# A change to a kernel

A Trainium2 kernel in raw Bass. Each change is traced through the code before it is run; then its result is given, and at the end why.

## The inputs

The reference program's inputs, by name, type and shape:

~~~text
x: float32 [4, 1024, 256]
ctx_1024: float32 [4, 64, 256]
g_xattn: float32 [1]
g_ffn: float32 [1]
L0_xattn_Wq: float32 [256, 256]
L0_xattn_Wk: float32 [256, 256]
L0_xattn_Wv: float32 [256, 256]
L0_xattn_gru_wih: float32 [768, 256]
L0_xattn_gru_whh: float32 [768, 256]
L0_xattn_gru_bih: float32 [768]
L0_xattn_gru_bhh: float32 [768]
L0_xattn_slot_norm_w: float32 [256]
L0_xattn_input_norm_w: float32 [256]
L0_ffn_gate_w: float32 [16, 256]
L0_ffn_up_w: float32 [16, 1024, 256]
L0_ffn_up_b: float32 [16, 1024]
L0_ffn_gw: float32 [16, 1024, 256]
L0_ffn_gb: float32 [16, 1024]
L0_ffn_down_w: float32 [16, 256, 1024]
L0_ffn_down_b: float32 [16, 256]
L0_ffn_sh_gate_w: float32 [512, 256]
L0_ffn_sh_up_w: float32 [512, 256]
L0_ffn_sh_down_w: float32 [256, 512]
~~~

## The kernel

This version passes the check below. Parts that the changes do not touch are left out, as marked.

~~~python
import concourse.bass as bass
from concourse import mybir
from contextlib import ExitStack
F32 = mybir.dt.float32
F32R = mybir.dt.float32r
F16 = mybir.dt.float16
I32 = mybir.dt.int32
U32 = mybir.dt.uint32
ALU = mybir.AluOpType
ACT = mybir.ActivationFunctionType
AX = mybir.AxisListType.X
P = 128
GROUP = 512
# ... lines 14 to 16 left out
    def __init__(self, eng, sem, done=0):
        self.eng, self.sem, self.n = eng, sem, done
# ... lines 19 to 33 left out
def flamingo_kernel(nc, x, ctx_tok, tanh_in, wq, wk_t, wv_t, wih_t, whh_t, vectors, gate_t,
                    w_expert, gate_b, up_b, down_b, w_shared, out):
    T, D = x.shape
    M = ctx_tok.shape[0]
    B = 4
    MB = M // B
    KC = D // P
    G = T // GROUP
    PAIRS = B // 2
    GPP = G // PAIRS
    ITERS = 3
    SCALE = float(D) ** -0.5
    RMS_EPS, LN_EPS, ATTN_EPS = 1e-6, 1e-5, 1e-6
    assert KC == 2 and MB == 64 and T // B == 2 * GROUP and GPP == 4
    with ExitStack() as whole:
# ... lines 49 to 54 left out
        def sem(name):
            return whole.enter_context(nc.semaphore(name))
# ... lines 57 to 61 left out
        slots = ssb("slots", [P, KC, T])
        slots_hi = ssb("slots_hi", [P, KC, T], F32R)
        slots_lo = ssb("slots_lo", [P, KC, T], F32R)
        attention = ExitStack()
# ... lines 66 to 72 stand in the diff
        square = asb("square", [P, 2, KC, GROUP])
        ones_half = asb("ones_half", [P, 2, P])
        half_mask = asb("half_mask", [P, P])
        ones_col = asb("ones_col", [P, 1])
        attn_eps = asb("attn_eps", [P, 1])
        half_b_rz = asb("half_b_rz", [P, 4])
        b_xn = asb("b_xn", [P, 2])
        half_b_hn = asb("half_b_hn", [P, 2])
        ssq = aps("ssq", [P, 512])
        s_hi = sem("s_hi")
        s_lo = sem("s_lo")
# ... lines 84 to 89 stand in the diff
                pe.wait_ge(*wait_read)
            for blk in range(BLK):
                col = (pair * GPP + g4) * BLK + blk
                last = nc.tensor.matmul(ssq[:, col:col + 1], square[:, g4 % 2, 0, blk * P:(blk + 1) * P],
# ... lines 94 to 104 left out
        G1 = GPP
# ... lines 106 to 115 left out
        def first_low(dve, g):
            sl = slice(g * GROUP, (g + 1) * GROUP)
            dve.wait_ge(s_hi, g + 1)
            nc.vector.tensor_tensor(slots_lo[:, :, sl], slots[:, :, sl], slots_hi[:, :, sl].bitcast(F32),
                                    ALU.subtract).then_inc(s_lo, 1)
        with ExitStack() as setup:
# ... lines 122 to 126 left out
            wk_sb = lsb("wk_sb", [P, KC, D])
            wv_sb = lsb("wv_sb", [P, KC, D])
            wih_sb = lsb("wih_sb", [P, KC, 3 * D])
            whh_sb = lsb("whh_sb", [P, KC, 3 * D])
# ... lines 131 to 137 left out
            vw_f = lsb("vw_f", [P, PAIRS, 3 * D])
# ... lines 139 to 146 left out
            W = 3 * D // 2
# ... lines 148 to 155 left out
            t_pn = sem("t_pn")
            w_pn = sem("w_pn")
            m_w = sem("m_w")
# ... lines 159 to 164 stand in the diff
            def _(sp):
                sp.dma_start(ctx_sb[:, :, :], ctx_tok.rearrange("(t p) d -> p t d", p=P)).then_inc(l_ctx, 16)
                sp.dma_start(wk_sb[:, :, :], wk_t.rearrange("(k p) n -> p k n", p=P)).then_inc(l_wk, 16)
                sp.dma_start(xs[:, 0:BLK, :], xv[0]).then_inc(l_x[0], 16)
                sp.dma_start(wv_sb[:, :, :], wv_t.rearrange("(k p) n -> p k n", p=P)).then_inc(l_wv, 16)
                sp.dma_start(wq_sb[:, :, :], wq.rearrange("(k p) n -> p k n", p=P)).then_inc(l_wq, 16)
# ... lines 171 to 176 stand in the diff
                for g in range(1, G1, 2):
                    act.dma_start(xs[:, g * BLK:(g + 1) * BLK, :], xv[g]).then_inc(l_x[g], 16)
                act.dma_start(whh_sb[:, :, :], whh_t.rearrange("(k p) n -> p k n", p=P)).then_inc(l_whh, 16)
# ... lines 180 to 184 left out
                nc.scalar.activation(whh_hi[:, :, :], whh_sb[:, :, :], ACT.Copy).then_inc(a_whi, 1)
                for i, dst in enumerate((kp_t, vp_t)):
                    act.wait_ge(m_w, i + 1)
                    nc.scalar.activation(dst[:, :, :], bank[:, 1 + i, :], ACT.Copy).then_inc(e_w, 1)
# ... lines 189 to 192 left out
                for k in range(KC):
                    last = nc.scalar.activation(kq_f[:, k, :], bank[:, 0, k * M:(k + 1) * M], ACT.Copy,
# ... lines 195 to 198 left out
                for b in range(B):
                    lo = (b % 2) * MB
                    nc.scalar.activation(kq_hi[:, :, b, lo:lo + MB], kq_f[:, :, b * MB:(b + 1) * MB],
                                         ACT.Copy).then_inc(a_whi, 1)
                for n in range(2 * PAIRS):
                    act.wait_ge(m_w, 4 + n)
# ... lines 205 to 211 stand in the diff
                    nc.scalar.activation(slots_hi[:, :, sl], slots[:, :, sl], ACT.Copy).then_inc(s_hi, 1)
                    if g >= 2:
                        act.wait_ge(s_ss, g - 1)
                    nc.scalar.activation(square[:, g % 2, :, :], slots[:, :, sl], ACT.Square).then_inc(s_sqk, 1)
            @block.gpsimd
            def _(pool):
# ... lines 218 to 225 left out
                nc.gpsimd.memset(ones_half[:, 0, 0:MB], 1.0).then_inc(c_pool, 1)
                nc.gpsimd.memset(ones_half[:, 1, MB:P], 1.0).then_inc(c_pool, 1)
                nc.gpsimd.memset(half_mask[0:MB, 0:MB], 1.0).then_inc(c_pool, 1)
# ... lines 229 to 231 left out
                nc.gpsimd.memset(half_mask[MB:P, MB:P], 1.0).then_inc(c_pool, 1)
                pool.wait_ge(c_pool, 12)
                pool.wait_ge(a_whi, 1)
                nc.gpsimd.tensor_tensor(whh_lo[:, :, :], whh_sb[:, :, :], whh_hi[:, :, :].bitcast(F32),
                                        ALU.subtract).then_inc(p_wlo, 1)
                for b in range(B):
                    lo = (b % 2) * MB
                    pool.wait_ge(a_whi, 2 + b)
                    nc.gpsimd.tensor_tensor(kq_lo[:, :, b, lo:lo + MB], kq_f[:, :, b * MB:(b + 1) * MB],
                                            kq_hi[:, :, b, lo:lo + MB].bitcast(F32), ALU.subtract).then_inc(p_wlo, 1)
# ... lines 242 to 251 stand in the diff
                pe.wait_ge(v0, V_PN)
                for t in range(M // P):
# ... lines 254 to 258 left out
                for w, (l, n) in enumerate(((wk_sb, l_wk), (wv_sb, l_wv))):
# ... lines 260 to 273 left out
                for n in range(2 * PAIRS):
# ... lines 275 to 288 left out
            def _(dve):
# ... lines 290 to 311 left out
                def normalise(g):
                    for t in range(g * BLK, (g + 1) * BLK):
                        nc.vector.tensor_scalar(xs[:, t, :], xs[:, t, :], mv[:, t, 0:1], rstd[:, t:t + 1],
                                                ALU.subtract, ALU.mult).then_inc(n_x, 1)
# ... lines 316 to 322 left out
                for g in range(G1):
                    dve.wait_ge(t_x, g + 1)
                    sl = slice(g * GROUP, (g + 1) * GROUP)
                    nc.vector.tensor_copy(slots[:, :, sl], turn[:, g % 2, :, :]).then_inc(s_s0, 1)
# ... lines 327 to 332 stand in the diff
            tz = lsb("tz", [P, KC, GROUP])
            hb = lsb("hb", [P, KC, GROUP])
            nn = lsb("nn", [P, KC, GROUP])
            pre = lsb("pre", [P, GROUP])
            dif = lsb("dif", [P, GROUP])
# ... lines 338 to 345 stand in the diff
            rms = lsb("rms", [P, GPP * BLK])
            rms_t = lsb("rms_t", [P, GPP * BLK])
# ... lines 348 to 358 left out
            gate_r, gate_z, gate_h, gate_x = (gate_banks[:, i, :] for i in range(4))
            rms_b = lps("rms_b", [P, GROUP])
            score = lps("score", [P, 2, GROUP])
            m_r, m_z, m_h, m_x = (sem(f"m_{n}") for n in "rzhx")
            a_r, a_z, a_h, a_n = (sem(f"a_{n}") for n in "rzhn")
            v_q = sem("v_q")
            v_pre, v_dif, v_mix, v_new = (sem(f"v_{n}") for n in ("pre", "dif", "mix", "new"))
# ... lines 366 to 368 left out
            m_score, m_rms, m_csum = sem("m_score"), sem("m_rms"), sem("m_csum")
            a_rms, a_csum = sem("a_rms"), sem("a_csum")
# ... lines 371 to 376 stand in the diff
            n_x1 = sem("n_x1")
            def x_tile(g):
                return (tr, tz, hb, nn)[g - G1][:, :, :].rearrange("p k (b d) -> p (k b) d", d=D)
            def turn_banks1(g):
                return gate_banks[:, g % 2 * KC:(g % 2 + 1) * KC, :]
            UNITS = 2 * G
            def tokens(pair, g4):
                g = pair * GPP + g4
                return slice(g * GROUP, (g + 1) * GROUP)
            block = loop.enter_context(nc.Block())
            @block.sync
# ... lines 388 to 399 stand in the diff
                        pe.wait_ge(s_lo, it * G + pair * GPP + g4 + 1)
                    def from_slots(out, f, stop):
                        n = 0
                        for k in range(KC):
                            for w, s in ((whh_hi, slots_hi), (whh_hi, slots_lo), (whh_lo, slots_hi)):
                                n += 1
                                last = nc.tensor.matmul(out[:, :], w[:, k, f * P:(f + 1) * P], s[:, k, sl],
# ... lines 407 to 431 stand in the diff
                            for k in range(KC):
                                for w, x_ in ((kq_hi, slots_hi), (kq_hi, slots_lo), (kq_lo, slots_hi)):
                                    n += 1
                                    last = nc.tensor.matmul(score[:, h, :], w[:, k, 2 * pair + b, :], x_[:, k, sl],
                                                            start=(n == 1), stop=(n == 6 * KC))
                        last.then_inc(m_score, 1)
# ... lines 438 to 447 left out
                def column_sums(s):
                    pe.wait_ge(v_rsum, s + 1)
                    for h in range(2):
                        nc.tensor.matmul(score[:, h, :], rsum[:, :], expo[:, h * GROUP:(h + 1) * GROUP],
                                         start=True, stop=True).then_inc(m_csum, 1)
                def half_iteration(it, pair, softmax, more):
                    s = 2 * it + pair + 1
                    first_run = G * it + GPP * pair + G
                    gru_unit(it, pair, 0, 0)
# ... lines 457 to 465 stand in the diff
                    gru_unit(it, pair, 1, 1)
                    if softmax:
                        spread_rms(s, 1)
                    if more:
                        sum_squares(pe, first_run, pair, 0, (v_ms, s + 1))
                    gru_unit(it, pair, 2, 0)
                    gru_unit(it, pair, 2, 1)
                    if softmax:
                        column_sums(s)
                    if more:
                        sum_squares(pe, first_run + 1, pair, 1, (v_ms, s + 1))
                    gru_unit(it, pair, 3, 0)
                    gru_unit(it, pair, 3, 1)
                    if more:
                        sum_squares(pe, first_run + 2, pair, 2, (v_ms, s + 1))
                def turn_first(g):
                    pe.wait_ge(n_x1, g - G1 + 1)
                    if g >= G1 + 2:
                        pe.wait_ge(s_s0, g - 1)
# ... lines 485 to 491 stand in the diff
                for g in range(G1, G):
                    turn_first(g)
# ... lines 494 to 496 left out
                with pe.Fori(0, ITERS - 1) as it:
                    half_iteration(it, 0, True, True)
                    half_iteration(it, 1, True, True)
                half_iteration(ITERS - 1, 0, True, False)
                half_iteration(ITERS - 1, 1, False, False)
            @block.scalar
            def _(act):
                def gru_unit(it, pair, g4, c, meanwhile=None):
                    u = it * UNITS + (pair * GPP + g4) * 2 + c
                    act.wait_ge(v_q, u + 2)
                    act.wait_ge(m_r, u + 1)
                    nc.scalar.activation(tr[:, c, :], gate_r[:, :], ACT.Tanh, bias=half_b_rz[:, c:c + 1],
                                         scale=0.5).then_inc(a_r, 1)
                    act.wait_ge(m_z, u + 1)
                    nc.scalar.activation(tz[:, c, :], gate_z[:, :], ACT.Tanh, bias=half_b_rz[:, 2 + c:3 + c],
                                         scale=0.5).then_inc(a_z, 1)
                    act.wait_ge(m_h, u + 1)
                    nc.scalar.activation(hb[:, c, :], gate_h[:, :], ACT.Identity, bias=half_b_hn[:, c:c + 1],
                                         scale=0.5).then_inc(a_h, 1)
                    if meanwhile is not None:
                        meanwhile()
# ... lines 518 to 524 stand in the diff
                    act.wait_ge(m_rms, 2 * s + h + 1)
                    nc.scalar.activation(rms_c[:, h, :], rms_b[:, :], ACT.Copy).then_inc(a_rms, 1)
                def exponentials(s):
                    act.wait_ge(v_neg, s + 1)
                    nc.scalar.activation(expo[:, :], expo[:, :], ACT.Exp, bias=neg_top[:, :],
                                         accum_out=den[:, :]).then_inc(a_exp, 1)
                def copy_csum(s):
                    for h in range(2):
                        act.wait_ge(m_csum, 2 * s + h + 1)
                        nc.scalar.activation(csum_c[:, h, :], score[:, h, :], ACT.Identity,
                                             bias=attn_eps[:, :]).then_inc(a_csum, 1)
# ... lines 536 to 547 stand in the diff
                    if softmax:
                        copy_rms(s, 0)
                    gru_unit(it, pair, 1, 1)
                    if softmax:
                        copy_rms(s, 1)
                    gru_unit(it, pair, 2, 0, high(pair, 1))
                    if softmax:
                        exponentials(s)
                    gru_unit(it, pair, 2, 1)
                    if softmax:
                        copy_csum(s)
                    gru_unit(it, pair, 3, 0, high(pair, 2))
# ... lines 560 to 567 stand in the diff
                    act.wait_ge(v_sh1, 1)
                    for b in range(BLK):
                        t = (g - G1) * BLK + b
# ... lines 571 to 573 left out
                def first_slots(g):
                    sl = slice(g * GROUP, (g + 1) * GROUP)
                    act.wait_ge(t_x, g + 1)
                    nc.scalar.activation(slots[:, :, sl], turn_banks1(g), ACT.Copy).then_inc(s_s0, 1)
# ... lines 578 to 590 left out
                with act.Fori(0, ITERS - 1) as it:
                    half_iteration(it, 0, True)
                    half_iteration(it, 1, True)
                half_iteration(ITERS - 1, 0, True, more=False)
                half_iteration(ITERS - 1, 1, False, more=False)
            @block.vector
            def _(dve):
                def gru_unit(it, pair, g4, c, meanwhile=None):
                    u = it * UNITS + (pair * GPP + g4) * 2 + c
                    sl = tokens(pair, g4)
                    dve.wait_ge(a_r, u + 2)
                    dve.wait_ge(a_h, u + 2)
                    nc.vector.scalar_tensor_tensor(pre[:, :], tr[:, c, :], 1.0, hb[:, c, :], ALU.add,
                                                   ALU.mult).then_inc(v_q, 1)
                    dve.wait_ge(v_q, u + 3)
                    dve.wait_ge(m_x, u + 1)
                    nc.vector.tensor_tensor(pre[:, :], pre[:, :], gate_x[:, :], ALU.add).then_inc(v_pre, 1)
                    if meanwhile is not None:
                        meanwhile()
                    dve.wait_ge(a_n, u + 1)
                    nc.vector.tensor_tensor(dif[:, :], slots[:, c, sl], nn[:, c, :], ALU.subtract).then_inc(v_dif, 1)
                    dve.wait_ge(v_dif, u + 1)
                    dve.wait_ge(a_z, u + 2)
                    nc.vector.scalar_tensor_tensor(dif[:, :], tz[:, c, :], 1.0, dif[:, :], ALU.add,
                                                   ALU.mult).then_inc(v_mix, 1)
                    dve.wait_ge(v_mix, u + 1)
                    nc.vector.scalar_tensor_tensor(slots[:, c, sl], dif[:, :], 0.5, nn[:, c, :], ALU.mult,
                                                   ALU.add).then_inc(v_new, 1)
                def token_rms(s, pair):
                    dve.wait_ge(s_ss, GPP * (s + 1))
                    cols = slice(pair * GPP * BLK, (pair + 1) * GPP * BLK)
                    nc.vector.tensor_scalar(ms[:, :], ssq[:, cols], 1.0 / D, RMS_EPS, ALU.mult,
# ... lines 623 to 631 left out
                    w = GPP * BLK
# ... lines 633 to 636 left out
                def scale_scores(s, h):
                    dve.wait_ge(m_score, 2 * s + h + 1)
                    dve.wait_ge(a_rms, 2 * s + h + 1)
                    nc.vector.tensor_tensor(expo[:, h * GROUP:(h + 1) * GROUP], score[:, h, :], rms_c[:, h, :],
                                            ALU.mult).then_inc(v_mul, 1)
                def maximum(s):
                    dve.wait_ge(v_mul, 2 * s + 2)
                    nc.vector.reduce_max(top[:, :], expo[:, :], AX).then_inc(v_top, 1)
                    dve.wait_ge(v_top, s + 1)
                    nc.vector.tensor_scalar(neg_top[:, :], top[:, :], -1.0, None, ALU.mult).then_inc(v_neg, 1)
                def token_sum(s):
                    dve.wait_ge(a_exp, s + 1)
                    nc.vector.reciprocal(rden[:, :], den[:, :]).then_inc(v_rden, 1)
                    dve.wait_ge(v_rden, s + 1)
# ... lines 651 to 667 stand in the diff
                    gru_unit(it, pair, 0, 1, lambda: attention_lo(s - 1, pair, 1))
                    if softmax:
                        token_rms(s, 1 - pair)
                    gru_unit(it, pair, 1, 0)
                    if softmax:
                        scale_scores(s, 0)
                    gru_unit(it, pair, 1, 1)
                    if softmax:
                        scale_scores(s, 1)
                        maximum(s)
                    gru_unit(it, pair, 2, 0)
                    if softmax:
# ... lines 680 to 693 stand in the diff
                    dve.wait_ge(l_x1[g - G1], 16)
                    for b in range(BLK):
                        ln.add(nc.vector.bn_stats(stats1[:, (g - G1) * BLK + b, :], x_tile(g)[:, b, :]))
# ... lines 697 to 700 left out
                token_sum(0)
                ln.wait()
# ... lines 703 to 717 stand in the diff
                    half_iteration(it, 1, True)
                half_iteration(ITERS - 1, 0, True)
                half_iteration(ITERS - 1, 1, False)
            @block.gpsimd
            def _(pool):
                def multiply(g):
                    sl = slice(g * GROUP, (g + 1) * GROUP)
                    nc.gpsimd.tensor_tensor(square[:, g % 2, :, :], slots[:, :, sl], slots[:, :, sl],
# ... lines 726 to 730 left out
                    pool.wait_ge(s_sqk, g + 1)
                    add_squares(pool, g)
# ... lines 733 to 739 stand in the diff
                        pool.wait_ge(s_sqk, run + 1)
                        add_squares(pool, g)
                        pool.wait_ge(s_hi, run + 1)
                        nc.gpsimd.tensor_tensor(slots_lo[:, :, sl], slots[:, :, sl], slots_hi[:, :, sl].bitcast(F32),
                                                ALU.subtract).then_inc(s_lo, 1)
# ... lines 745 to 753 left out
        ROW = D + E
# ... lines 755 to 760 left out
        rows = nc.dram_tensor("token_rows", (T, ROW), F32, kind="Internal").ap()
        ids = nc.dram_tensor("token_ids", (E, CAP), U32, kind="Internal").ap()
        xrows = x.rearrange("(g b p) (k q) -> g p k b q", b=BLK, p=P, k=KC)
        hrows = rows[:, 0:D].rearrange("(g b p) (k q) -> g p k b q", b=BLK, p=P, k=KC)
# ... lines 765 to 772 left out
        with ExitStack() as dense:
# ... lines 774 to 777 left out
            before = lsb("before", [P, P])
# ... lines 779 to 849 left out
            def _(sp):
                def load_x(g):
                    if g >= 2:
                        sp.wait_ge(v_x1, g - 1)
# ... lines 854 to 856 left out
                def store_h(g):
                    sp.wait_ge(a_norm, g + 1)
# ... lines 859 to 863 left out
                sp.dma_start(gw_f[:, :, :], gate_t.rearrange("(k p) e -> p k e", p=P)).then_inc(l_gw, 16)
                sp.dma_start(raw[:, 0:FS, :], w_shared).then_inc(l_sh, 16)
# ... lines 866 to 872 left out
                sp.wait_ge(a_sh, 1)
                sp.wait_ge(p_sh, FS)
                sp.dma_start(raw[:, 0:HALF_F, :], w_expert[0, :, 0:HALF_F, :]).then_inc(l_w[0], 16)
                sp.wait_ge(a_score, 1)
# ... lines 877 to 880 left out
                def store_y(g):
                    sp.wait_ge(p_y, g + 1)
# ... lines 883 to 886 left out
                sp.wait_ge(m_ids, 1)
                sp.dma_start(raw[:, HALF_F:FE, :], w_expert[0, :, HALF_F:FE, :]).then_inc(l_w[1], 16)
                store_y(G - 1)
                sp.wait_ge(w_y, 16 * G + 1)
                sp.wait_ge(w_score, 16 * BLK)
                for i in range(2):
                    sp.wait_ge(w_rows[i], 16 * KC * G // 2)
# ... lines 894 to 898 left out
            def _(pool):
# ... lines 900 to 916 left out
                for g in range(G - 2):
                    if g >= 2:
                        f = g - 2
                        pool.wait_ge(a_sh, 1)
                        nc.gpsimd.tensor_tensor(sh_lo[:, f, :], raw[:, f, :], sh_hi[:, f, :].bitcast(F32),
                                                ALU.subtract).then_inc(p_sh, 1)
                    sl = slice(g * GROUP, (g + 1) * GROUP)
                    pool.wait_ge(a_hf, g + 1)
                    pool.wait_ge(a_hh, g + 1)
                    nc.gpsimd.tensor_tensor(slots_lo[:, :, sl], h_f[g % 2][:, :, :],
                                            slots_hi[:, :, sl].bitcast(F32), ALU.subtract).then_inc(h_lo, 1)
                def hidden_lo(n, f):
                    pool.wait_ge(a_hid, n + 3)
                    nc.gpsimd.tensor_tensor(hid_lo[:, f % FS, :], hid[:, f % 2, :], hid_hi[:, f % FS, :].bitcast(F32),
                                            ALU.subtract).then_inc(p_lo, 1)
# ... lines 932 to 934 left out
                pool.sem_inc(p_lo, 2)
# ... lines 936 to 958 left out
            def _(pe):
# ... lines 960 to 979 left out
                def router(g):
                    pe.wait_ge(h_lo, g + 1)
                    sl = slice(g * GROUP, (g + 1) * GROUP)
# ... lines 983 to 990 left out
                def into_hidden(n, g, f, between=None):
                    sl = bass.ds(g * GROUP, GROUP)
                    for bank, s_m, s_v, c in ((f % 2, m_g, a_silu, 0), (2 + f % 2, m_u, v_hid, 2)):
                        pe.wait_ge(s_v, n + 1)
                        m = 0
                        for k in range(KC):
                            if c == 2 and k == 1 and between is not None:
                                between()
                            cols = slice((c + k) * P, (c + k + 1) * P)
# ... lines 1000 to 1038 left out
                pe.sem_inc(m_dn, FS)
# ... lines 1040 to 1082 left out
            def _(act):
# ... lines 1084 to 1094 left out
                def copy_h(g):
                    act.wait_ge(t_h, g + 1)
                    sl = slice(g * GROUP, (g + 1) * GROUP)
                    if g < G - 2:
                        if g >= 2:
                            act.wait_ge(h_lo, g - 1)
                        nc.scalar.activation(h_f[g % 2][:, :, :], wide[:, 2:4, :], ACT.Copy).then_inc(a_hf, 1)
                    nc.scalar.activation(slots_hi[:, :, sl], wide[:, 2:4, :], ACT.Copy).then_inc(a_hh, 1)
                def hidden(n, f):
# ... lines 1104 to 1108 left out
                    nc.scalar.activation(hid_hi[:, f % FS, :], hid[:, f % 2, :], ACT.Copy).then_inc(a_hid, 1)
# ... lines 1110 to 1124 left out
                nc.scalar.activation(sh_hi[:, :, :], raw[:, 0:FS, :], ACT.Copy).then_inc(a_sh, 1)
# ... lines 1126 to 1134 left out
                act.sem_inc(a_silu, 2)
                act.sem_inc(a_hid, 2)
                act.sem_inc(a_y, 1)
                act.sem_inc(w_y, 1)
                hidden(0, 0)
                act.wait_ge(t_score, 1)
                nc.scalar.activation(score_t[:, :], logit[:, :], ACT.Copy).then_inc(a_score, 1)
# ... lines 1142 to 1162 left out
            def _(dve):
                st = Steps(dve, v2)
                def layer_norm(q):
                    for g in (2 * q, 2 * q + 1):
                        sl = slice(g * GROUP, (g + 1) * GROUP)
# ... lines 1168 to 1192 left out
                nc.vector.tensor_tensor(gw_lo[:, :, P - E:P], gw_f[:, :, :], gw_hi[:, :, P - E:P].bitcast(F32),
                                        ALU.subtract).then_inc(v_gw, 1)
# ... lines 1195 to 1197 left out
                for g in (G - 2, G - 1):
                    sl = slice(g * GROUP, (g + 1) * GROUP)
                    dve.wait_ge(a_hh, g + 1)
                    nc.vector.tensor_tensor(slots_lo[:, :, sl], wide[:, 2:4, :], slots_hi[:, :, sl].bitcast(F32),
                                            ALU.subtract).then_inc(h_lo, 1)
# ... lines 1203 to 1208 left out
                dve.sem_inc(v_hid, 2)
# ... lines 1210 to 1249 left out
                dve.sem_inc(v_tot, 1)
# ... lines 1251 to 1259 left out
                dve.sem_inc(v_tot, 1)
# ... lines 1261 to 1300 left out
        with ExitStack() as experts:
# ... lines 1302 to 1331 left out
            def _(sp):
                sp.dma_start(b_gate[:, :, :], gate_b).then_inc(l_b, 16)
                sp.dma_start(b_up[:, :, :], up_b).then_inc(l_b, 16)
                sp.dma_start(b_down[:, :, :], down_b.rearrange("(a e) d -> a e d", a=1).to_broadcast([P, E, D]))\
                    .then_inc(l_b, 16)
                with sp.Fori(0, E - 1) as e:
                    for h in range(2):
                        sp.wait_ge(a_w, e * FE + (h + 1) * HALF_F)
                        sp.wait_ge(v_w, e * FE + (h + 1) * HALF_F)
# ... lines 1341 to 1344 left out
            def _(pool):
                def gather(e):
# ... lines 1347 to 1349 left out
                    pool.sem_inc(p_step, 1)
# ... lines 1351 to 1353 left out
                def turn_of(e, more):
                    pool.wait_ge(g_in_, 16 * BLK * (e + 1))
                    pool.sem_inc(p_step, 1)
                    nc.gpsimd.tensor_copy(idx_out[:, :], idx_in[:, :]).then_inc(p_out, 1)
                    if more:
# ... lines 1359 to 1361 left out
                        pool.sem_inc(p_step, 1)
# ... lines 1363 to 1365 left out
                    pool.sem_inc(p_step, 1)
# ... lines 1367 to 1370 left out
                    pool.sem_inc(p_sums, 1)
                pool.sem_inc(p_sums, 1)
# ... lines 1373 to 1376 left out
            def _(pe):
# ... lines 1378 to 1420 left out
                pe.sem_inc(k_dn, FE)
# ... lines 1422 to 1426 left out
            def _(act):
                def split(e, f):
# ... lines 1429 to 1431 left out
                    nc.scalar.activation(w_hi[:, f, :], raw[:, f, :], ACT.Copy).then_inc(a_w, 1)
                def rows_hi(e):
                    act.wait_ge(t_xt, e + 1)
                    nc.scalar.activation(xt_hi[:, :, :], exps[:, :, :], ACT.Copy).then_inc(a_xt, 1)
                def expert(e, more):
                    for f in range(FE):
# ... lines 1438 to 1449 left out
                        nc.scalar.activation(eh_hi[:, f % RING, :], ehid[:, f % 2, :], ACT.Copy).then_inc(k_hi, 1)
                    if more:
                        rows_hi(e + 1)
                act.sem_inc(k_silu, 2)
                act.sem_inc(k_hi, 2)
# ... lines 1455 to 1464 left out
            def _(dve):
                def split(e, f):
                    dve.wait_ge(a_w, e * FE + f + 1)
                    nc.vector.tensor_tensor(w_lo[:, f, :], raw[:, f, :], w_hi[:, f, :].bitcast(F32),
                                            ALU.subtract).then_inc(v_w, 1)
                def rows_lo(e):
                    dve.wait_ge(a_xt, e + 1)
                    nc.vector.tensor_tensor(xt_lo[:, :, :], exps[:, :, :], xt_hi[:, :, :].bitcast(F32),
                                            ALU.subtract).then_inc(v_xt, 1)
# ... lines 1474 to 1490 left out
                def expert(e, more):
                    for f in range(FE):
# ... lines 1493 to 1504 left out
                        nc.vector.tensor_tensor(eh_lo[:, f % RING, :], ehid[:, f % 2, :],
                                                eh_hi[:, f % RING, :].bitcast(F32), ALU.subtract).then_inc(k_lo, 1)
# ... lines 1507 to 1511 left out
                dve.sem_inc(k_out, 1)
                dve.sem_inc(k_hid, 2)
# ... lines 1514 to 1572 left out
~~~

## The check

Each version is built for the chip and then run in the instruction-level simulator with its race detector on. The run must end, and the outputs must be finite and agree with the reference within bounds. A version can fail by a data race, a semaphore race, a deadlock, NaN or inf, wrong values, a read of memory that it has not written, or a refusal by the build. The simulator fills memory that was never written with NaN and refuses most reads of bytes that still belong to an earlier tile.

## Change 1, to the kernel above

~~~diff
--- before.py
+++ after.py
@@ -66,7 +66,7 @@
         asb, aps = tensors(attention)
         whh_hi = asb("whh_hi", [P, KC, 3 * D], F32R)
         whh_lo = asb("whh_lo", [P, KC, 3 * D], F32R)
-        vw_hi = asb("vw_hi", [P, PAIRS, 3 * D], F32R)
+        vw_hi = asb("vw_hi", [P, PAIRS, 2, 3 * D], F32R)
         vw_lo = asb("vw_lo", [P, PAIRS, 3 * D], F32R)
         kq_hi = asb("kq_hi", [P, KC, B, P], F32R)
         kq_lo = asb("kq_lo", [P, KC, B, P], F32R)
@@ -84,6 +84,8 @@
         s_sqk = sem("s_sqk")
         s_sq = sem("s_sq")
         s_ss = sem("s_ss")
+        def rows_of(b):
+            return slice(b * MB, (b + 1) * MB)
         def sum_squares(pe, run, pair, g4, wait_read=None):
             pe.wait_ge(s_sq, run + 1)
             if wait_read is not None:
@@ -159,6 +161,8 @@
             e_w = sem("e_w")
             a_whi = sem("a_whi")
             p_wlo = sem("p_wlo")
+            v_wlo = sem("v_wlo")
+            d_vw = sem("d_vw")
             n_x = sem("n_x")
             block = setup.enter_context(nc.Block())
             @block.sync
@@ -171,6 +175,10 @@
                 sp.dma_start(xs[:, 2 * BLK:3 * BLK, :], xv[2]).then_inc(l_x[2], 16)
                 sp.dma_start(wih_sb[:, :, :], wih_t.rearrange("(k p) n -> p k n", p=P)).then_inc(l_wih, 16)
                 sp.dma_start(g_in[:, :], tanh_in.rearrange("(a n) -> a n", a=1).to_broadcast([P, 2])).then_inc(l_g, 16)
+                sp.wait_ge(a_whi, 1 + B + 2)
+                for b in range(2):
+                    sp.dma_start(vw_hi[rows_of(1 - b), :, b, :].bitcast(F32), vw_hi[rows_of(b), :, b, :].bitcast(F32)).then_inc(d_vw, 16)
+                sp.wait_ge(d_vw, 32)
             @block.scalar
             def _(act):
                 act.dma_start(vecs[:, :], vectors).then_inc(l_vec, 16)
@@ -205,7 +213,8 @@
                     nc.scalar.activation(vw_f[:, n // 2, (n % 2) * W:(n % 2 + 1) * W], bank[:, vw_bank[n], 0:W],
                                          ACT.Copy).then_inc(e_w, 1)
                 act.wait_ge(e_w, 3 + 2 * PAIRS)
-                nc.scalar.activation(vw_hi[:, :, :], vw_f[:, :, :], ACT.Copy).then_inc(a_whi, 1)
+                for b in range(2):
+                    nc.scalar.activation(vw_hi[rows_of(b), :, b, :], vw_f[rows_of(b), :, :], ACT.Copy).then_inc(a_whi, 1)
                 for g in range(G1):
                     act.wait_ge(s_s0, g + 1)
                     sl = slice(g * GROUP, (g + 1) * GROUP)
@@ -242,10 +251,6 @@
                 for g in range(G1):
                     pool.wait_ge(s_sqk, g + 1)
                     add_squares(pool, g)
-                    if g == 0:
-                        pool.wait_ge(a_whi, 2 + B)
-                        nc.gpsimd.tensor_tensor(vw_lo[:, :, :], vw_f[:, :, :], vw_hi[:, :, :].bitcast(F32),
-                                                ALU.subtract).then_inc(p_wlo, 1)
             @block.tensor
             def _(pe):
                 pe.wait_ge(c_pool, 12)
@@ -327,6 +332,11 @@
                     if g + 2 < G1:
                         normalise(g + 2)
                     first_low(dve, g)
+                    if g < 2:
+                        b = g
+                        dve.wait_ge(a_whi, 1 + B + b + 1)
+                        nc.vector.tensor_tensor(vw_lo[rows_of(b), :, :], vw_f[rows_of(b), :, :],
+                                                vw_hi[rows_of(b), :, b, :].bitcast(F32), ALU.subtract).then_inc(v_wlo, 1)
         with ExitStack() as loop:
             lsb, lps = tensors(loop)
             tr = lsb("tr", [P, KC, GROUP])
@@ -338,8 +348,8 @@
             expo = lsb("expo", [P, 2 * GROUP])
             rms_c = lsb("rms_c", [P, 2, GROUP])
             csum_c = lsb("csum_c", [P, 2, GROUP])
-            attn_hi = lsb("attn_hi", [P, PAIRS, 2 * GROUP], F32R)
-            attn_lo = lsb("attn_lo", [P, PAIRS, 2 * GROUP], F32R)
+            attn = lsb("attn", [P, PAIRS, 2, 2 * GROUP], F32R)
+            attn_lo = lsb("attn_lo", [P, GROUP], F32R)
             diag = lsb("diag", [P, GPP * BLK, P])
             rsum = lsb("rsum", [P, P])
             ms = lsb("ms", [P, GPP * BLK])
@@ -371,6 +381,7 @@
             v_mul, v_top, v_neg, a_exp, v_rden, v_rsum = (sem(n) for n in
                                                           ("v_mul", "v_top", "v_neg", "a_exp", "v_rden", "v_rsum"))
             v_rec, v_attn, a_attn, v_alo = sem("v_rec"), sem("v_attn"), sem("a_attn"), sem("v_alo")
+            d_alo = sem("d_alo")
             l_x1 = [sem(f"loaded_x{g}") for g in range(G1, G)]
             v_ln1 = sem("v_ln1")
             v_sh1 = sem("v_sh1")
@@ -388,12 +399,22 @@
             def _(sp):
                 for g in range(G1, G):
                     sp.dma_start(x_tile(g), xv[g]).then_inc(l_x1[g - G1], 16)
+                def move_low(s, pair, h):
+                    sp.wait_ge(v_alo, 2 * s + h + 1)
+                    for b in range(2):
+                        sp.dma_start(attn[rows_of(1 - b), pair, b, h * GROUP:(h + 1) * GROUP].bitcast(F32),
+                                     attn_lo[rows_of(b), :].bitcast(F32)).then_inc(d_alo, 16)
+                with sp.Fori(0, ITERS) as it:
+                    for pair in range(PAIRS):
+                        for h in range(2):
+                            move_low(2 * it + pair, pair, h)
+                sp.wait_ge(d_alo, 32 * 2 * PAIRS * ITERS)
             @block.tensor
             def _(pe):
                 def gru_unit(it, pair, g4, c):
                     u = it * UNITS + (pair * GPP + g4) * 2 + c
                     sl = tokens(pair, g4)
-                    rows = slice((g4 // 2) * MB, (g4 // 2 + 1) * MB)
+                    b = g4 // 2
                     half = slice((g4 % 2) * GROUP, (g4 % 2 + 1) * GROUP)
                     if c == 0:
                         pe.wait_ge(s_hi, it * G + pair * GPP + g4 + 1)
@@ -407,25 +428,39 @@
                                                         start=(n == 1), stop=(stop and n == 3 * KC))
                         return last
                     def from_attention(out, f, start):
-                        for n, (w, a) in enumerate(((vw_hi, attn_hi), (vw_hi, attn_lo), (vw_lo, attn_hi))):
-                            last = nc.tensor.matmul(out[:, :], w[rows, pair, f * P:(f + 1) * P],
-                                                    a[rows, pair, half], start=(start and n == 0), stop=(n == 2))
-                        return last
+                        cols = slice(f * P, (f + 1) * P)
+                        nc.tensor.matmul(out[:, :], vw_hi[:, pair, b, cols], attn[:, pair, b, half],
+                                         start=start, stop=False)
+                        return nc.tensor.matmul(out[:, :], vw_lo[rows_of(b), pair, cols], attn[rows_of(b), pair, b, half],
+                                                start=False, stop=True)
+                    def wait_attention():
+                        pe.wait_ge(a_attn, 4 * it + 2 * pair + g4 % 2 + 1)
+                        pe.wait_ge(d_alo, 32 * (4 * it + 2 * pair + g4 % 2 + 1))
                     pe.wait_ge(a_r, u + 1)
                     from_slots(gate_r, c, False)
-                    if c == 0:
-                        pe.wait_ge(a_attn, 4 * it + 2 * pair + g4 % 2 + 1)
-                        pe.wait_ge(v_alo, 4 * it + 2 * pair + g4 % 2 + 1)
-                    from_attention(gate_r, c, False).then_inc(m_r, 1)
-                    pe.wait_ge(a_z, u + 1)
-                    from_slots(gate_z, 2 + c, False)
-                    from_attention(gate_z, 2 + c, False).then_inc(m_z, 1)
-                    pe.wait_ge(a_h, u + 1)
-                    from_slots(gate_h, 4 + c, True).then_inc(m_h, 1)
+                    if c == 0 and g4 == 0:
+                        pe.wait_ge(a_z, u + 1)
+                        from_slots(gate_z, 2 + c, False)
+                        pe.wait_ge(a_h, u + 1)
+                        from_slots(gate_h, 4 + c, True).then_inc(m_h, 1)
+                        wait_attention()
+                        from_attention(gate_r, c, False).then_inc(m_r, 1)
+                        from_attention(gate_z, 2 + c, False).then_inc(m_z, 1)
+                    else:
+                        if c == 0:
+                            wait_attention()
+                        from_attention(gate_r, c, False).then_inc(m_r, 1)
+                        pe.wait_ge(a_z, u + 1)
+                        from_slots(gate_z, 2 + c, False)
+                        from_attention(gate_z, 2 + c, False).then_inc(m_z, 1)
+                        pe.wait_ge(a_h, u + 1)
+                        from_slots(gate_h, 4 + c, True).then_inc(m_h, 1)
                     pe.wait_ge(v_pre, u + 1)
                     from_attention(gate_x, 4 + c, True).then_inc(m_x, 1)
-                def scores(s, pair):
+                def scores(s, pair, split_before):
                     for h in range(2):
+                        for part in (s_hi, s_lo):
+                            pe.wait_ge(part, split_before + GPP - 1 + h)
                         n = 0
                         for b in range(2):
                             sl = tokens(pair, 2 * b + h)
@@ -457,9 +492,7 @@
                     gru_unit(it, pair, 0, 1)
                     if softmax:
                         sum_squares(pe, first_run - 1, 1 - pair, GPP - 1, (v_ms, s))
-                        pe.wait_ge(s_hi, first_run)
-                        pe.wait_ge(s_lo, first_run)
-                        scores(s, 1 - pair)
+                        scores(s, 1 - pair, first_run - GPP)
                     gru_unit(it, pair, 1, 0)
                     if softmax:
                         spread_rms(s, 0)
@@ -485,7 +518,7 @@
                     turn_group(x_tile(g), turn_banks1(g))
                 sum_squares(pe, G1 - 2, 0, G1 - 2)
                 sum_squares(pe, G1 - 1, 0, G1 - 1)
-                scores(0, 0)
+                scores(0, 0, 0)
                 spread_rms(0, 0)
                 spread_rms(0, 1)
                 column_sums(0)
@@ -518,7 +551,7 @@
                     act.wait_ge(v_pre, u + 2)
                     nc.scalar.activation(nn[:, c, :], pre[:, :], ACT.Tanh, bias=b_xn[:, c:c + 1]).then_inc(a_n, 1)
                 def slots_high(it, pair, g4):
-                    act.wait_ge(v_new, it * UNITS + (pair * GPP + g4) * 2 + 2)
+                    act.wait_ge(v_new, it * UNITS + (pair * GPP + g4) * 2 + 3)
                     sl = tokens(pair, g4)
                     nc.scalar.activation(slots_hi[:, :, sl], slots[:, :, sl], ACT.Copy).then_inc(s_hi, 1)
                 def copy_rms(s, h):
@@ -536,12 +569,20 @@
                 def attention_hi(s, pair, h):
                     act.wait_ge(v_attn, 2 * s + h + 1)
                     half = slice(h * GROUP, (h + 1) * GROUP)
-                    nc.scalar.activation(attn_hi[:, pair, half], expo[:, half], ACT.Copy).then_inc(a_attn, 1)
+                    for b in range(2):
+                        last = nc.scalar.activation(attn[rows_of(b), pair, b, half], expo[rows_of(b), half], ACT.Copy)
+                    last.then_inc(a_attn, 1)
                 def half_iteration(it, pair, softmax, more=True):
                     s = 2 * it + pair + 1
                     def high(p, g4):
                         return (lambda: slots_high(it, p, g4)) if more else None
-                    gru_unit(it, pair, 0, 0, high(0, GPP - 1) if pair == 1 else None)
+                    if pair == 0:
+                        def last_high():
+                            act.wait_ge(s_lo, (it + 1) * G - 1)
+                            slots_high(it - 1, 1, GPP - 1)
+                        gru_unit(it, pair, 0, 0, last_high)
+                    else:
+                        gru_unit(it, pair, 0, 0, high(0, GPP - 1))
                     attention_hi(s - 1, pair, 1)
                     gru_unit(it, pair, 0, 1)
                     gru_unit(it, pair, 1, 0, high(pair, 0))
@@ -560,8 +601,6 @@
                     if softmax:
                         attention_hi(s, 1 - pair, 0)
                     gru_unit(it, pair, 3, 1)
-                    if more and pair == 1:
-                        slots_high(it, pair, GPP - 1)
                 for free in (a_r, a_z, a_h):
                     act.sem_inc(free, 1)
                 def normalise(g):
@@ -651,17 +690,22 @@
                     nc.vector.tensor_scalar(rsum[:, :], half_mask[:, :], rden[:, :], None, ALU.mult).then_inc(v_rsum, 1)
                 def half_of(h):
                     return slice(h * GROUP, (h + 1) * GROUP)
-                def csum_reciprocal(s, h):
+                def csum_reciprocal(s, h, part):
                     dve.wait_ge(a_csum, 2 * s + h + 1)
-                    nc.vector.reciprocal(csum_c[:, h, :], csum_c[:, h, :]).then_inc(v_rec, 1)
+                    cols = slice(part * GROUP // 2, (part + 1) * GROUP // 2)
+                    nc.vector.reciprocal(csum_c[:, h, cols], csum_c[:, h, cols]).then_inc(v_rec, 1)
                 def attention_half(s, h):
-                    dve.wait_ge(v_rec, 2 * s + h + 1)
+                    dve.wait_ge(v_rec, 4 * s + 2 * h + 2)
                     nc.vector.scalar_tensor_tensor(expo[:, half_of(h)], expo[:, half_of(h)], rden[:, :], csum_c[:, h, :],
                                                    ALU.mult, ALU.mult).then_inc(v_attn, 1)
-                def attention_lo(s, pair, h):
+                def attention_lo(s, pair, h, first=False):
                     dve.wait_ge(a_attn, 2 * s + h + 1)
-                    nc.vector.tensor_tensor(attn_lo[:, pair, half_of(h)], expo[:, half_of(h)],
-                                            attn_hi[:, pair, half_of(h)].bitcast(F32), ALU.subtract).then_inc(v_alo, 1)
+                    if not first:
+                        dve.wait_ge(d_alo, 32 * (2 * s + h))
+                    for b in range(2):
+                        last = nc.vector.tensor_tensor(attn_lo[rows_of(b), :], expo[rows_of(b), half_of(h)],
+                                                       attn[rows_of(b), pair, b, half_of(h)].bitcast(F32), ALU.subtract)
+                    last.then_inc(v_alo, 1)
                 def half_iteration(it, pair, softmax):
                     s = 2 * it + pair + 1
                     gru_unit(it, pair, 0, 0)
@@ -680,14 +724,18 @@
                         token_sum(s)
                     gru_unit(it, pair, 2, 1)
                     if softmax:
-                        csum_reciprocal(s, 0)
+                        csum_reciprocal(s, 0, 0)
+                        csum_reciprocal(s, 0, 1)
                     gru_unit(it, pair, 3, 0, (lambda: attention_half(s, 0)) if softmax else None)
                     if softmax:
-                        csum_reciprocal(s, 1)
                         attention_lo(s, 1 - pair, 0)
-                    gru_unit(it, pair, 3, 1, (lambda: attention_half(s, 1)) if softmax else None)
+                        csum_reciprocal(s, 1, 0)
+                    gru_unit(it, pair, 3, 1, (lambda: csum_reciprocal(s, 1, 1)) if softmax else None)
+                    if softmax:
+                        attention_half(s, 1)
                 dve.sem_inc(v_q, 2)
                 dve.sem_inc(v_pre, 1)
+                dve.sem_inc(v_new, 1)
                 token_rms(0, 0)
                 ln = Steps(dve, v_ln1)
                 for g in range(G1, G):
@@ -703,15 +751,18 @@
                 ln_chain(dve, ln, stats1, mv1, var1[:, :], rstd1[:, :], rtmp1[:, :])
                 nc.vector.scalar_tensor_tensor(shift1[:, :], mv1[:, :, 0], -1.0, rstd1[:, :], ALU.mult,
                                                ALU.mult).then_inc(v_sh1, 1)
-                csum_reciprocal(0, 0)
+                csum_reciprocal(0, 0, 0)
+                csum_reciprocal(0, 0, 1)
                 attention_half(0, 0)
-                csum_reciprocal(0, 1)
-                attention_lo(0, 0, 0)
+                csum_reciprocal(0, 1, 0)
+                csum_reciprocal(0, 1, 1)
+                attention_lo(0, 0, 0, first=True)
                 attention_half(0, 1)
                 for g in range(G1, G):
                     sl = slice(g * GROUP, (g + 1) * GROUP)
                     dve.wait_ge(s_s0, g + 1)
-                    nc.vector.tensor_copy(slots_hi[:, :, sl], slots[:, :, sl]).then_inc(s_hi, 1)
+                    if g < G - 1:
+                        nc.vector.tensor_copy(slots_hi[:, :, sl], slots[:, :, sl]).then_inc(s_hi, 1)
                     first_low(dve, g)
                 with dve.Fori(0, ITERS - 1) as it:
                     half_iteration(it, 0, True)
@@ -733,7 +784,7 @@
                 with pool.Fori(0, ITERS - 1) as it:
                     for g in range(G):
                         run = it * G + g + G
-                        pool.wait_ge(v_new, it * UNITS + 2 * g + 2)
+                        pool.wait_ge(v_new, it * UNITS + 2 * g + 3)
                         pool.wait_ge(s_ss, run - 1)
                         sl = slice(g * GROUP, (g + 1) * GROUP)
                         multiply(g)
~~~

### Trace

1. Hunks in order.
   - `vw_hi` becomes [P, 2, 2, 768] F32R; `rows_of(b)` is added.
   - Setup semaphores `v_wlo`, `d_vw`. SP copies `vw_hi` across partition halves. ACT writes `vw_hi` in two row halves. Pool's `vw_lo` write goes; DVE writes it in two halves.
   - Loop buffers: `attn` [P,2,2,1024], `attn_lo` [P,512], semaphore `d_alo`, SP's `move_low`.
   - PE: merged `from_attention`, new order in the first unit of a half, `scores` waits per half.
   - ACT: `slots_high` waits one higher, `attention_hi` in two pieces, the last group's high part moved into the next iteration.
   - DVE: quarter reciprocals, `attention_lo` with `d_alo`, `attention_half(s, 1)` moved, `sem_inc(v_new, 1)`, no high copy for g=7. Pool's `v_new` wait is one higher.

2. Space. T=4096, so `slots`, `slots_hi`, `slots_lo` take 3 x 32768 = 98304 bytes per partition. `whh_*` take 12288, `vw_hi` 12288, `vw_lo` 6144, `kq_*` 8192, `square` 8192, the ones and mask buffers 1536: 146944 so far. Printed loop buffers: tr/tz/hb/nn 16384, pre/dif 4096, expo/rms_c/csum_c 12288, attn 16384, attn_lo 2048, diag 8192, rsum 512: 59904. Sum 206848 of about 212992. Small printed buffers and omitted ones remain, so the total cannot be formed; about 6 KiB is left for statistics and vectors. No overflow is shown.

3. Does `vw_hi` get every row? ACT writes `vw_hi[rows_of(b), :, b, :]`: `a_whi` was 1+4=5, then 6 and 7. SP waits `1 + B + 2` = 7, then copies rows 0..63 of slot 0 to 64..127, and rows 64..127 of slot 1 to 0..63. Sources and destinations are disjoint. Both DMAs share `d_vw`, but the only wait is the full 32. All four quarters are written before the block ends. Both sides are viewed as F32, so there is no cast, which the Trainium skill's DMA page would confine to GpSimd.

4. DVE's `vw_lo`: waits 6 for b=0 and 7 for b=1, and all operands start at partition 0 or both inputs and output at 64. The two-quadrant hazard of the Trainium skill's VectorE page is absent. These increments precede ACT's `s_hi`, so no cycle. `p_wlo` now ends at 5; no printed line waits for 6, and the omitted lines cannot be judged.

5. Is the arithmetic the same? For b=0, rows 0..63 of `attn[:, pair, 0]` hold high and rows 64..127 low. `vw_hi[:, pair, 0]` holds the same high weights in both halves. The 128-row matmul gives hi*hi + hi*lo; the second adds `vw_lo` times high on `rows_of(b)`. Three products, as before. Gate r and z pass start=False after `from_slots` opened the bank; x passes True. In the new order r, z and h groups are open together but in separate banks.

6. `d_alo`: move k=2s+h waits `v_alo >= k+1` and adds 32. DVE waits `32 * (2 * s + h)` before rewriting the single `attn_lo`: k=0 skips, k=1 waits 32, k=11 waits 352. Thus the next move cannot start before the previous one landed, and shared counts are not ambiguous. PE waits 32(k+1). SP's loop runs 3*2*2=12 moves, ending at 384; DVE makes s=0..5, two each, 12. They agree.

7. Increments only on `last` in `attention_hi` and `attention_lo`: does the first piece land? ACT and DVE are strict FIFO by the Trainium skill. For DVE the second piece starts in another quadrant than the first, so it is held until earlier instructions finish. For ACT the pieces run in queue order and the later one's completion signals; nothing printed lets it overtake.

8. Can the attention matmuls read `attn` while it is rewritten? `attention_hi(s, 1 - pair, 0)` follows ACT's unit (3,0) of `pair`, whose `m_r` came after every PE read of the other pair, in matmul order. The DMA comes later still, behind `v_alo`. Closed.

9. Counts of `v_rec`: four per s. For s=0, h=0 needs 2, h=1 needs 4; for s=5, 22 and 24. Calls (0,0),(0,1) precede `attention_half(s, 0)`; (1,0),(1,1) precede `attention_half(s, 1)`. Halves are columns 0..255 and 256..511. The later `attention_half(s, 1)` feeds ACT's `attention_hi(s-1, pair, 1)` after unit (0,0). Does unit (0,0) need it? It uses g4%2=0, waits `a_attn` 4*it+2*pair+1 only, so no cycle.

10. `v_new` starts at 1. Unit (pair,g4,1) brings it to it*16+(pair*4+g4)*2+3, as ACT and Pool now wait. `last_high` waits (it-1)*16+14+3: it=0 gives 1, it=1 gives 17, it=2 gives 33. The value stays positive, though the intermediate `it - 1` is negative in the first trip; modular register arithmetic gives the same result.

11. `s_hi` and g=7, it=0. DVE brings `s_hi` to 7, then `first_low(7)` waits 8. ACT reaches `last_high` after m_r, m_z, m_h of unit 0. PE gives these from `s_hi`, `s_lo` >= 1, `a_attn` >= 1 and `d_alo` >= 32, whose DVE parts come before the g loop. ACT waits `s_lo >= 7`, met by `first_low(6)`, then makes `s_hi` 8. DVE goes on. No cycle, and the wait orders DVE's seven increments before ACT's. ACT's preloop `attention_hi(0, 0, 0)` lies in omitted lines.

12. Does that ACT read of `slots` g=7 see ACT's own write? `s_lo >= 7` proves only `s_s0 >= 7`. The other chain is `m_h`: `turn_banks1(7)` is gate banks 2 and 3, and unit 0 overwrites `gate_h`, bank 2, so PE must be behind `s_s0` = 8. Lines 494 to 496, just before the loop, are left out; `m_h >= 1` carries whatever they wait for. No fault is shown.

13. it=1: ACT waits `s_lo >= 15`, from Pool g=6 (needs `v_new` 15, `s_ss` 13, `s_hi` 15, all from the earlier trip). ACT makes `s_hi` 16 and Pool g=7 takes it. it=2 waits 23 and gives 24, matching Pool's last wait 1*8+7+8+1=24. The removed tail call equals the moved one, and the pair==0 branch ignores `more`, so it also runs at it=2.

14. `scores` waits. s=1: split_before 4, so 7 for groups 4 and 6, then 8 for 5 and 7. s=2: 11 and 12. s=0: 3 and 4. Each covers its largest group. Score banks were released by `copy_csum`, which ACT runs before the `a_attn` PE already waited for.

15. Weighing: all printed counters balance, every new row is written, and no cycle appears. The riskiest new access is the DMA of low parts into `attn` out of the single `attn_lo`; `dve.wait_ge(d_alo, 32 * (2 * s + h))` and PE's `d_alo` wait close it. What remains is g=7's deferred high copy leaning on omitted lines, and memory. The forecast is a pass.

Verdict before the run: it passes the check (chance of passing: 80 in 100).

### Result

The version passed the check.

## Why change 1 passed

A near version failed with a data race:

~~~text
RaceCondition: Serialization hazard (Pool instruction with Q7 core 0 reading SBUF partitions 64-79 then Pool instruction with Q7 core 4 reading SBUF partitions 64-79): the earlier instruction is Pool instruction #25 and engine Pool is only synchronized with Pool instructions through #24 when the current instruction issues; two Q7 cores both reading, or both writing, the same 16 SBUF partitions at the same time can corrupt data and hang the Pool engine (seen on trn2 hardware). Make the Pool engine wait for the earlier instruction's completion before it issues the current one.
Earlier instruction:
[cut]
~~~

From that version to this one (the hunks that bear on the fault; 11 others are left out):

~~~diff
--- before.py
+++ after.py
@@ -162,4 +162,5 @@
             a_whi = sem("a_whi")
             p_wlo = sem("p_wlo")
+            v_wlo = sem("v_wlo")
             d_vw = sem("d_vw")
             n_x = sem("n_x")
@@ -251,11 +252,4 @@
                     pool.wait_ge(s_sqk, g + 1)
                     add_squares(pool, g)
-                    if g == 0:
-                        pool.wait_ge(a_whi, 1 + B + 2)
-                        for b in range(2):
-                            if b:
-                                pool.wait_ge(p_wlo, 1 + B + b)
-                            nc.gpsimd.tensor_tensor(vw_lo[rows_of(b), :, :], vw_f[rows_of(b), :, :],
-                                                    vw_hi[rows_of(b), :, b, :].bitcast(F32), ALU.subtract).then_inc(p_wlo, 1)
             @block.tensor
             def _(pe):
@@ -339,4 +333,9 @@
                         normalise(g + 2)
                     first_low(dve, g)
+                    if g < 2:
+                        b = g
+                        dve.wait_ge(a_whi, 1 + B + b + 1)
+                        nc.vector.tensor_tensor(vw_lo[rows_of(b), :, :], vw_f[rows_of(b), :, :],
+                                                vw_hi[rows_of(b), :, b, :].bitcast(F32), ALU.subtract).then_inc(v_wlo, 1)
         with ExitStack() as loop:
             lsb, lps = tensors(loop)
~~~

The easiest place to break was the half-partition subtraction that makes `vw_lo`. The near version ran it on Pool as `vw_lo[rows_of(b), :, :]`. Cores are counted from the operand's start partition, so with b=1, rows 64 to 127, core 0 reads partitions 64-79. In a full-width instruction starting at 0, core 4 reads them.

The near version waited on `p_wlo` between its two halves but put no wait after the second. The next trip's `add_squares(pool, g)` was guarded only by `pool.wait_ge(s_sqk, g + 1)`, which does not show that the second half has completed. The message names #25 with core 0 and Pool synchronised only through #24. The later instruction is cut, so `add_squares` for g=1 is the likely partner. The rule comes from the message.

This version removes that block. DVE, which has no Q7 cores, does the subtraction after `dve.wait_ge(a_whi, 1 + B + b + 1)`, which is 6 then 7, with both inputs and the output starting on the same partition. The one Pool instruction still printed that starts at partition 64, the memset of `half_mask[MB:P, MB:P]`, is followed by `pool.wait_ge(c_pool, 12)`; the lines just before it are left out. The kernel before the change used full-width `vw_lo[:, :, :]`, which keeps each core on its own partitions.

The trace in hindsight. The forecast was right. Recounted, one phrase is off: step 11 speaks of DVE's seven increments, but of `s_hi` DVE makes only three, for g=4 to 6, after ACT's four in the setup block; the order it draws from the wait still holds. Step 4 came nearest the deciding place: it checked DVE's waits 6 and 7 and the start partitions, but never asked what the half-partition form would have done on Pool, so the Q7 core rule is missing. Steps 6, 11 and 13 closed the other real risks: 12 moves ending at 384, and waits 7, 15 and 23 on `s_lo`. Steps 4 and 12 rested on left-out lines (`p_wlo` waits, lines 494 to 496), step 2 on an incomplete total with 6144 bytes left, and step 10 guessed at arithmetic on `it - 1`. The pass settles these doubts for the build and simulator; a chip is not run.

To carry over. When an elementwise operation is split by partition halves, check which engine runs it: on Pool, a half starting at partition 64 uses different Q7 cores from a full-width instruction, so its neighbours on both sides need a wait for completion.
